# Ordering the Pool-queue prefetch of the transposed activations that share four semaphores in the MoE phase

A Trainium2 kernel in raw Bass, reviewed for correctness before it was run.

## The reference

~~~python
import numpy as np
import jax
import jax.numpy as jnp
def _softmax(x, axis=-1):
    return jax.nn.softmax(x, axis=axis)
def _gelu(x):
    return jax.nn.gelu(x, approximate=True)
def _silu(x):
    return jax.nn.silu(x)
def _sigmoid(x):
    return jax.nn.sigmoid(x)
def _layernorm(x, axis=-1, eps=1e-05):
    m = jnp.mean(x, axis=axis, keepdims=True)
    v = jnp.var(x, axis=axis, keepdims=True)
    return (x - m) / jnp.sqrt(v + eps)
def _scatter_add(tgt, idx, src, axis=0):
    return tgt.at[idx].add(src)
def _segment_sum(src, seg, n):
    return jax.ops.segment_sum(src, seg, n)
kernel_name = 'mk_seq_postln_d1_jaxref_r4_817bd3'
def setup_inputs(seed: int=0):
    np.random.seed(seed)
    _w = jnp.asarray
    def _L0_attn_setup():
        import jax, jax.numpy as jnp
        import numpy as np
        from jax import lax
        D_MODEL = 256
        D_STATE = 16
        D_CONV = 4
        EXPAND = 2
        D_INNER = D_MODEL * EXPAND
        DT_RANK = 64
        BATCH = 2
        SEQ = 1024
        DT_MIN, DT_MAX = (0.001, 0.1)
        key = jax.random.key(seed)
        ks = jax.random.split(key, 12)
        xavier = lambda k, shape: jax.random.normal(k, shape, jnp.float32) * np.float32(np.sqrt(2.0 / (shape[0] + shape[1])))
        x = jax.random.normal(ks[0], (BATCH, SEQ, D_MODEL), jnp.float32)
        in_proj_w = xavier(ks[1], (2 * D_INNER, D_MODEL))
        in_proj_b = jnp.zeros((2 * D_INNER,), jnp.float32)
        conv_w = jax.random.normal(ks[2], (D_INNER, D_CONV), jnp.float32) * 0.02
        conv_b = jnp.zeros((D_INNER,), jnp.float32)
        A_log = jnp.log(jnp.tile(jnp.arange(1, D_STATE + 1, dtype=jnp.float32)[:, None], (1, D_INNER)))
        D = jnp.ones((D_INNER,), jnp.float32)
        x_proj_w = xavier(ks[3], (DT_RANK + 2 * D_STATE, D_INNER))
        dt_proj_w = jax.random.normal(ks[4], (D_INNER, DT_RANK), jnp.float32) * np.float32(DT_RANK ** (-0.5))
        dt = jnp.exp(jax.random.uniform(ks[5], (D_INNER,), jnp.float32) * np.float32(np.log(DT_MAX) - np.log(DT_MIN)) + np.float32(np.log(DT_MIN)))
        dt_proj_b = dt + jnp.log(-jnp.expm1(-dt))
        out_proj_w = xavier(ks[6], (D_MODEL, D_INNER))
        out_proj_b = jnp.zeros((D_MODEL,), jnp.float32)
        return {'x': x, 'in_proj_w': in_proj_w, 'in_proj_b': in_proj_b, 'conv_w': conv_w, 'conv_b': conv_b, 'A_log': A_log, 'D': D, 'x_proj_w': x_proj_w, 'dt_proj_w': dt_proj_w, 'dt_proj_b': dt_proj_b, 'out_proj_w': out_proj_w, 'out_proj_b': out_proj_b}
    _L0_attn_in = _L0_attn_setup()
    def _L0_ffn_setup():
        import jax, jax.numpy as jnp
        import numpy as np
        B, S, D = (2, 512, 256)
        I = 128
        E = 16
        TOP_K = 2
        def _mlp(x, wg, wu, wd):
            return jnp.einsum('bsi,id->bsd', jax.nn.silu(x @ wg) * (x @ wu), wd)
        key = jax.random.key(seed)
        ks = jax.random.split(key, 10)
        sc_d = 1.0 / np.sqrt(D)
        sc_i = 1.0 / np.sqrt(I)
        return {'x': jax.random.normal(ks[0], (B, S, D), dtype=jnp.float32), 'gate_w': jax.random.normal(ks[1], (D, E), dtype=jnp.float32) * sc_d, 'gate_b': jnp.zeros((E,), dtype=jnp.float32), 'shared_wg': jax.random.normal(ks[2], (D, I), dtype=jnp.float32) * sc_d, 'shared_wu': jax.random.normal(ks[3], (D, I), dtype=jnp.float32) * sc_d, 'shared_wd': jax.random.normal(ks[4], (I, D), dtype=jnp.float32) * sc_i, 'experts_wg': jax.random.normal(ks[5], (E, D, I), dtype=jnp.float32) * sc_d, 'experts_wu': jax.random.normal(ks[6], (E, D, I), dtype=jnp.float32) * sc_d, 'experts_wd': jax.random.normal(ks[7], (E, I, D), dtype=jnp.float32) * sc_i}
    _L0_ffn_in = _L0_ffn_setup()
    _d = {'L0_attn_x': _L0_attn_in['x'], 'L0_attn_in_proj_w': _L0_attn_in['in_proj_w'], 'L0_attn_in_proj_b': _L0_attn_in['in_proj_b'], 'L0_attn_conv_w': _L0_attn_in['conv_w'], 'L0_attn_conv_b': _L0_attn_in['conv_b'], 'L0_attn_A_log': _L0_attn_in['A_log'], 'L0_attn_D': _L0_attn_in['D'], 'L0_attn_x_proj_w': _L0_attn_in['x_proj_w'], 'L0_attn_dt_proj_w': _L0_attn_in['dt_proj_w'], 'L0_attn_dt_proj_b': _L0_attn_in['dt_proj_b'], 'L0_attn_out_proj_w': _L0_attn_in['out_proj_w'], 'L0_attn_out_proj_b': _L0_attn_in['out_proj_b'], 'L0_ffn_gate_w': _L0_ffn_in['gate_w'], 'L0_ffn_gate_b': _L0_ffn_in['gate_b'], 'L0_ffn_shared_wg': _L0_ffn_in['shared_wg'], 'L0_ffn_shared_wu': _L0_ffn_in['shared_wu'], 'L0_ffn_shared_wd': _L0_ffn_in['shared_wd'], 'L0_ffn_experts_wg': _L0_ffn_in['experts_wg'], 'L0_ffn_experts_wu': _L0_ffn_in['experts_wu'], 'L0_ffn_experts_wd': _L0_ffn_in['experts_wd']}
    _x0 = _d['L0_attn_x']
    _d['L0_attn_x'] = jax.random.normal(jax.random.fold_in(jax.random.key(seed), 1), (4, 2048, 256), dtype=_x0.dtype)
    del _x0
    return _d
def reference(L0_attn_x, L0_attn_in_proj_w, L0_attn_in_proj_b, L0_attn_conv_w, L0_attn_conv_b, L0_attn_A_log, L0_attn_D, L0_attn_x_proj_w, L0_attn_dt_proj_w, L0_attn_dt_proj_b, L0_attn_out_proj_w, L0_attn_out_proj_b, L0_ffn_gate_w, L0_ffn_gate_b, L0_ffn_shared_wg, L0_ffn_shared_wu, L0_ffn_shared_wd, L0_ffn_experts_wg, L0_ffn_experts_wu, L0_ffn_experts_wd):
    def _L0_attn_ref(x, in_proj_w, in_proj_b, conv_w, conv_b, A_log, D, x_proj_w, dt_proj_w, dt_proj_b, out_proj_w, out_proj_b):
        import jax, jax.numpy as jnp
        import numpy as np
        from jax import lax
        D_MODEL = 256
        D_STATE = 16
        D_CONV = 4
        EXPAND = 2
        D_INNER = D_MODEL * EXPAND
        DT_RANK = 64
        BATCH = 2
        SEQ = 1024
        DT_MIN, DT_MAX = (0.001, 0.1)
        b, L, _ = x.shape
        xz = x @ in_proj_w.T + in_proj_b
        x_in, z = jnp.split(xz, 2, axis=-1)
        x_pad = jnp.pad(x_in, ((0, 0), (D_CONV - 1, 0), (0, 0)))
        x_conv = conv_b
        x_conv = sum((x_pad[:, k:k + L, :] * conv_w[None, None, :, k] for k in range(D_CONV))) + conv_b
        x_conv = jax.nn.silu(x_conv)
        x_dbl = x_conv @ x_proj_w.T
        dt_low = x_dbl[..., :DT_RANK]
        Bm = x_dbl[..., DT_RANK:DT_RANK + D_STATE]
        Cm = x_dbl[..., DT_RANK + D_STATE:]
        dt = jax.nn.softplus(dt_low @ dt_proj_w.T + dt_proj_b)
        A = -jnp.exp(A_log).T
        safe_A = jnp.where(jnp.abs(A) < 1e-06, jnp.ones_like(A), A)
        def step(h, inp):
            xt, dtt, Bt, Ct = inp
            A_bar = jnp.exp(dtt[..., None] * A)
            B_bar = (A_bar - 1.0) / safe_A * Bt[:, None, :]
            h = A_bar * h + B_bar * xt[..., None]
            y = jnp.einsum('bds,bs->bd', h, Ct) + D * xt
            return (h, y)
        xs = (jnp.swapaxes(x_conv, 0, 1), jnp.swapaxes(dt, 0, 1), jnp.swapaxes(Bm, 0, 1), jnp.swapaxes(Cm, 0, 1))
        h0 = jnp.zeros((b, D_INNER, D_STATE), x.dtype)
        _, ys = lax.scan(step, h0, xs)
        y = jnp.swapaxes(ys, 0, 1) * jax.nn.silu(z)
        return y @ out_proj_w.T + out_proj_b
    def _L0_ffn_ref(x, gate_w, gate_b, shared_wg, shared_wu, shared_wd, experts_wg, experts_wu, experts_wd):
        import jax, jax.numpy as jnp
        import numpy as np
        B, S, D = (2, 512, 256)
        I = 128
        E = 16
        TOP_K = 2
        def _mlp(x, wg, wu, wd):
            return jnp.einsum('bsi,id->bsd', jax.nn.silu(x @ wg) * (x @ wu), wd)
        router_logits = jax.nn.sigmoid(x @ gate_w + gate_b)
        expert_values, expert_indices = jax.lax.top_k(router_logits, k=TOP_K)
        expert_values = expert_values / jnp.sum(expert_values, axis=-1, keepdims=True)
        hg = jnp.einsum('bsd,edi->bsei', x, experts_wg)
        hu = jnp.einsum('bsd,edi->bsei', x, experts_wu)
        all_outputs = jnp.einsum('bsei,eid->bsed', jax.nn.silu(hg) * hu, experts_wd)
        selected = jnp.take_along_axis(all_outputs, expert_indices[..., None], axis=2)
        expert_weighted = jnp.sum(expert_values[..., None] * selected, axis=2)
        return x + _mlp(x, shared_wg, shared_wu, shared_wd) + expert_weighted
    x = L0_attn_x
    x = _layernorm(x + _L0_attn_ref(x, L0_attn_in_proj_w, L0_attn_in_proj_b, L0_attn_conv_w, L0_attn_conv_b, L0_attn_A_log, L0_attn_D, L0_attn_x_proj_w, L0_attn_dt_proj_w, L0_attn_dt_proj_b, L0_attn_out_proj_w, L0_attn_out_proj_b), axis=-1)
    x = _layernorm(x + _L0_ffn_ref(x, L0_ffn_gate_w, L0_ffn_gate_b, L0_ffn_shared_wg, L0_ffn_shared_wu, L0_ffn_shared_wd, L0_ffn_experts_wg, L0_ffn_experts_wu, L0_ffn_experts_wd), axis=-1)
    return x
_drawn_inputs = setup_inputs
def setup_inputs(seed=0):
    import zlib
    import numpy as np
    out = dict(_drawn_inputs(seed))
    spreads = {'L0_attn_in_proj_b': (0.0, 0.553),
     'L0_attn_conv_b': (0.0, 0.1),
     'L0_attn_D': (1.0, 0.6),
     'L0_attn_out_proj_b': (0.0, 0.1),
     'L0_ffn_gate_b': (0.0, 0.1)}
    factors = {'L0_attn_conv_w': 3.769,
     'L0_attn_A_log': 8.0,
     'L0_attn_x_proj_w': 8.0,
     'L0_attn_dt_proj_w': 8.0,
     'L0_attn_dt_proj_b': 8.0}
    for name, (base, spread) in spreads.items():
        noise = np.random.default_rng([zlib.crc32(name.encode()), seed]).standard_normal(out[name].shape)
        drawn = base * np.exp(spread * noise) if base else spread * noise
        out[name] = jnp.asarray(drawn.astype(out[name].dtype))
    for name, factor in factors.items():
        out[name] = (out[name] * factor).astype(out[name].dtype)
    return out
~~~

## The kernel before

This version failed with a semaphore race:

~~~text
SemaphoreRace: PE (I-11865) waits for semaphore $160 x1_t_in0 >= 16, which can be met by Pool (I-10268) (incremented it to 16) and also by Pool (I-10292) (incremented it to 64): on hardware the wait may pass after either.
~~~

Parts that the change does not touch are left out, as marked.

~~~python
from contextlib import ExitStack
import concourse.bass as bass
from concourse import mybir
F32 = mybir.dt.float32
BF16 = mybir.dt.bfloat16
U32 = mybir.dt.uint32
ALU = mybir.AluOpType
ACT = mybir.ActivationFunctionType
P = 128
T = 512
NB, L, DM = 4, 2048, 256
NW = L // T
UNITS = NB * NW
DI = 512
CH = DI // P
KT = DM // P
NS = 16
TAPS = 4
HALO = TAPS - 1
RANK = 64
TT = T // P
EPS = 1e-5
NE = 16
IF = 128
ROOT_SCALE = 0.5170210782894934
LOG1P = ((-1.2051646770627222, 0.11629121211354453), (0.5217478157878973, 0.2974565636862504),
         (-0.7402138145551652, 0.7266668451772348), (-0.04424682055460984, 0.8759711051528496))
FACTORS = len(LOG1P)
LOGS = 4 * FACTORS
NORM = 16
POOL_HC = (1, 3, 5, 7, 9, 11, 13, 15)
ITEMS = CH * NS
HS = 8
HCS = 4
LAG = 2
LEAD = 4
LATE_FROM = 13
A_AHEAD = 3
# ... lines 39 to 48 left out
def batch(unit):
# ... lines 50 to 53 left out
    return half * 2 + k if k < 2 else half * (-2) + k
def wait(eng, sem, value):
    if not isinstance(value, int) or value > 0:
        eng.wait_ge(sem, value)
ROWS = UNITS * T
TILES = ROWS // P
REGION = ROWS + P
ROUTE = 26
class Kept:
    def __init__(self, nc):
        self.stack = ExitStack()
        def sb(name, shape, dt=F32):
            return self.stack.enter_context(nc.sbuf_tensor(name, shape, dt))
# ... lines 67 to 101 left out
def mamba(nc, d):
    d["kept"] = kept = Kept(nc)
    d["x1_t"] = nc.dram_tensor("x1_t_rows", (UNITS, P, KT, T), F32, kind="Internal").ap()
    with ExitStack() as ctx:
        def sb(name, shape, dt=F32):
            return ctx.enter_context(nc.sbuf_tensor(name, shape, dt))
        def psum(name, shape):
            return ctx.enter_context(nc.psum_tensor(name, shape, F32))
        def sem(name):
            return ctx.enter_context(nc.semaphore(name))
# ... lines 112 to 193 left out
        NP, NV = CH * len(POOL_HC), CH * (NS - len(POOL_HC))
# ... lines 195 to 200 left out
        PARTS = {"x": 2, "o": 4, "c": 4, "dl": 4, "bc": 4}
        last_chunk = ITEMS - NS
        PLACE = [("t0", 29), ("t1", 32), ("lg", 34), ("pf", 46), ("x0", 0), ("x1", 2), ("x2", 4), ("x3", 6), ("o0", 8), ("o1", 12), ("c0", 16), ("c1", 20),
                 ("c2", 24), ("c3", 28), ("z3", 33), ("dl", 35), ("bc", 39), ("d0", 43), ("d1", 44), ("d2", 45), ("d3", 46)]
        LATE_C = [f"C{s}" for s in range(LATE_FROM, NS)]
        PLACE = sorted(PLACE + [(t, 1 + 2 * k) for k, t in enumerate(LATE_C)], key=lambda t: t[1])
# ... lines 207 to 209 left out
        WHERE = dict(PLACE)
# ... lines 211 to 227 left out
        PREP = ["x", "c", "dl", "bc", "d", "B", "z0", "z1", "z2"] + [f"C{s}" for s in range(LATE_FROM)]
        ROUTING = ["t0", "t1", "lg", "pf"]
        OWN = ["z3", "o"] + ROUTING + LATE_C
        FIRST = len(Plan(PREP + LATE_C, 0).tiles)
        INNER = len(Plan(PREP + OWN, 0).tiles)
        AHEAD = FIRST - len(LATE_C) - len(ROUTING) - 2
# ... lines 234 to 275 left out
        EARLY = ["w_in", "b_in"]
        SMALL = ["taps", "d_skip", "a_log", "b_conv", "b_dt"]
        LATER = ["w_x", "w_dt", "w_out", "b_out", "w_gate", "b_gate"]
        holders = dict(w_in=w_in, w_x=w_x, w_dt=w_dt, w_out=w_out, b_out=b_out, w_gate=w_gate, b_gate=b_gate, b_in=b_in, taps=taps,
                       b_conv=b_conv, d_skip=d_skip, b_dt=b_dt, a_log=a_log)
        ADD_RELU_AT = (54, 58, 63)
# ... lines 282 to 306 left out
        @block.gpsimd
        def _(pool):
            nc.gpsimd.memset(ident[:], 0.0).then_inc(zeroed, 1)
            nc.gpsimd.memset(pick[:], 0.0).then_inc(zeroed, 1)
            nc.gpsimd.memset(carry[:], 0.0).then_inc(zeroed, 1)
            nc.gpsimd.memset(halo[:], 0.0).then_inc(zeroed, 1)
            pool.wait_ge(zeroed, 4)
            nc.gpsimd.memset(ones, 1.0).then_inc(zeroed, 1)
            pool.wait_ge(zeroed, 5)
            for k, (shift, _) in enumerate(LOG1P):
                nc.gpsimd.memset(shifts[:, k:k + 1], shift).then_inc(shifts_ready, 1)
            nc.gpsimd.affine_select(out=ident[:], in_=ident[:], compare_op=ALU.not_equal, fill=1.0, base=0,
                                    pattern=[[-1, P]], channel_multiplier=1).then_inc(ident_ready, 1)
            for n, row in enumerate((0, 64, 96)):
                wait(pool, pick_ready, n)
                nc.gpsimd.affine_select(out=pick[:], in_=pick[:], compare_op=ALU.not_equal, fill=1.0, base=-row,
                                        pattern=[[-1, 2 * NS]], channel_multiplier=1).then_inc(pick_ready, 1)
            nc.gpsimd.memset(kept.tri[:], 0.0).then_inc(routing_made, 1)
            nc.gpsimd.memset(kept.full[:], 1.0).then_inc(routing_made, 1)
            nc.gpsimd.memset(kept.mask[:], 1.0).then_inc(routing_made, 1)
            pool.wait_ge(routing_made, 3)
            nc.gpsimd.memset(kept.mask[:, :, 0:1], 0.0).then_inc(routing_made, 1)
            nc.gpsimd.affine_select(out=kept.tri[:], in_=kept.tri[:], compare_op=ALU.is_ge, fill=1.0, base=0,
# ... lines 330 to 340 left out
            def make_u(u, m):
                c, s = divmod(m, NS)
                if m == 0:
                    pool.wait_ge(x_conv_ready, count(u, 2, 2))
                if c == 0:
                    made_before(pool, u, f"B{s}")
                if u[1] > 0 or m >= HS:
                    ou, om = before(u, m, HS)
                    if on_pool(om):
                        hc_wait(pool, ou, om)
                    else:
                        pool.wait_ge(scanned, count(ou, ITEMS, om + 1))
                    if on_pool(om):
                        pool.wait_ge(carried, count(ou, ITEMS, carried_by(om)))
                nc.gpsimd.tensor_tensor(h[:, m % HS], x_conv[:, u[1] % 2, c], b_rep[:, s], ALU.mult).then_inc(u_ready, 1)
            def make_hc(u, m):
                pool.wait_ge(scanned, count(u, ITEMS, m + 1))
                if m < NS:
                    made_before(pool, u, f"C{m}")
                wait(pool, summed, count(u, ITEMS, m - HCS + 1))
                nc.gpsimd.tensor_tensor(hc[:, m % HCS], h[:, m % HS], c_rep[:, m % NS], ALU.mult).then_inc(hc_pool, 1)
            def add_relu(u, c):
                n, nq = later(u), (u[1] + 1) % 2
                pool.wait_ge(softplus_step, count(n, LOGS, (c + 1) * FACTORS))
                nc.gpsimd.tensor_tensor(dt_of(nq, c), dt_of(nq, c), poly[:, c % 2], ALU.add).then_inc(dt_ready, 1)
            def unit_program(u, plan):
                for m in range(ITEMS):
                    nu, nm = after(u, m, LEAD)
                    if plan is not second and m == ITEMS - 2 * TT - 1:
                        pool.wait_ge(route, count(later(u, -1), ROUTE, 24))
                    if not (plan is last and m + LEAD >= ITEMS):
                        make_u(nu, nm)
# ... lines 373 to 383 left out
            for m in range(LEAD):
                make_u((0, 0), m)
            whole(pool, unit_program)
            if on_pool(ITEMS - 1):
                make_hc((0, UNITS - 1), ITEMS - 1)
        @block.scalar
        def _(act):
# ... lines 391 to 402 left out
            def tile(u, plan, t):
# ... lines 404 to 415 left out
                if t in ("dl", "bc"):
                    act.wait_ge(filled[bank], plan.before(t, u) + 1)
                    if t == "dl":
                        wait(act, dt_ready, count(n, CH, 0))
                        nc.scalar.activation(dt_low, work[0:RANK, bank], ACT.Copy).then_inc(emptied[bank], 1)
                    else:
# ... lines 422 to 424 left out
                if kind == "B":
                    act.wait_ge(filled[bank], plan.before(t, u) + 1)
                    wait(act, u_ready, count(n, ITEMS, c + 1 - NS))
                    nc.scalar.activation(b_rep[:, c], work[:, bank], ACT.Copy).then_inc(emptied[bank], 1)
                elif kind == "C":
# ... lines 430 to 433 left out
                elif kind == "x":
                    act.wait_ge(filled[bank], plan.before(t, u) + 1)
                    wait(act, softplus_step, count(n, LOGS, 0))
                    nc.scalar.activation(x_in[:, c, HALO:], work[:, bank], ACT.Identity,
                                         bias=b_in[:, c:c + 1]).then_inc(emptied[bank], 1)
                elif kind == "c":
                    act.wait_ge(filled[bank], plan.before(t, u) + 1)
                    if c == 0:
                        wait(act, u_ready, count(u, ITEMS, 0))
                    nc.scalar.activation(x_conv[:, nq, c], work[:, bank], ACT.Identity,
                                         bias=b_conv[:, c:c + 1]).then_inc(emptied[bank], 1)
                elif kind == "z":
                    act.wait_ge(filled[bank], plan.before(t, u) + 1)
                    wait(act, gated, count(u if c == CH - 1 else n, CH, c + 1 - CH))
                    nc.scalar.activation(gate[:, c], work[:, bank], ACT.Identity,
                                         bias=b_in[:, CH + c:CH + c + 1]).then_inc(emptied[bank], 1)
                elif kind == "d":
                    act.wait_ge(filled[bank], plan.before(t, u) + 1)
                    wait(act, a_ready, count(u, ITEMS, (c + 1) * NS if c < CH - 1 else 0))
                    if c == 0:
                        act.wait_ge(halo_moved, count(n, 2, 2))
# ... lines 455 to 461 left out
            def squared(u, f):
                n = later(u)
                c, k = divmod(f, FACTORS)
                act.wait_ge(exp_neg_ready, count(n, CH, c + 1))
                wait(act, softplus_step, count(n, LOGS, f - 1))
                nc.scalar.activation(square[:, f % 2], x_arg[:, c], ACT.Square, scale=ROOT_SCALE,
                                     bias=shifts[:, k:k + 1]).then_inc(square_ready, 1)
# ... lines 469 to 511 left out
        def _(pe):
# ... lines 513 to 515 left out
            def add_item(u, m):
                c, s = divmod(m, NS)
                if s == 0:
                    wait(pe, gated, count(u, CH, c - 1))
                    if c == 0:
                        pe.wait_ge(x_conv_ready, count(u, 2, 2))
# ... lines 522 to 526 left out
            def tile(u, plan, t, part):
                n, q, nq = later(u), u[1] % 2, (u[1] + 1) % 2
                bank = plan.bank(t)
                if part == 0:
                    wait(pe, emptied[bank], plan.before(t, u))
                out = work[:, bank]
                if t in ("t0", "t1"):
# ... lines 534 to 617 left out
        def _(dve):
# ... lines 619 to 625 left out
            def invert_a():
                V = nc.vector
# ... lines 628 to 673 left out
            def make_hc(u, m):
                if m < NS:
                    made_before(dve, u, f"C{m}")
                dve.wait_ge(scanned, count(u, ITEMS, m + 1))
                wait(dve, summed, count(u, ITEMS, m - HCS + 1))
                c, s = divmod(m, NS)
                nc.vector.scalar_tensor_tensor(out=hc[:, m % HCS], in0=h_ps[:], scalar=a_inv[:, c, s:s + 1],
                                               in1=c_rep[:, s], op0=ALU.mult,
                                               op1=ALU.mult).then_inc(hc_vector, 1)
            def make_gated(u, c):
                dve.wait_ge(summed, count(u, ITEMS, (c + 1) * NS))
                dve.wait_ge(gate_ready, count(u, 2, c // 2 + 1))
                if c == CH - KT:
                    wait(dve, x1_t_out, count(u, 16, 0))
                if c == CH - 1:
                    wait(dve, route, count(u, ROUTE, 0))
                nc.vector.tensor_tensor(y_gated[:, c], y_ps[:, c % 2], gate[:, c], ALU.mult).then_inc(gated, 1)
            def halo_in(n):
                wait(dve, halo_moved, count(n, 2, 0))
                nc.vector.tensor_scalar(x_in[:, :, 0:HALO], halo[:, batch(n)], 1.0, None, ALU.mult).then_inc(halo_moved, 1)
            def halo_out(u, plan):
# ... lines 695 to 807 left out
            def split(u, plan):
                n, nq, bank = later(u), (u[1] + 1) % 2, plan.bank("bc")
                dve.wait_ge(high_ready, count(n, 1, 1))
                wait(dve, dt_ready, count(n, CH, 0))
                nc.vector.tensor_tensor(rest[64:], work[64:, bank], parts[64:], ALU.subtract).then_inc(emptied[bank], 1)
                dve.wait_ge(emptied[bank], plan.before("bc", u) + 1)
# ... lines 814 to 816 left out
            def softplus(u, plan, f):
# ... lines 818 to 820 left out
                if k == 0:
                    wait(dve, dt_ready, count(n, CH, c - 1))
                    if c == 0:
                        dve.wait_ge(split_step, count(n, 2, 2))
# ... lines 825 to 831 left out
            GATED_AT = {20: 0, 36: 1, 52: 2}
            ROUTE_AT = {}
# ... lines 834 to 882 left out
GROUP = 4
SLOT_TILES = 2 * TILES + NE
SPARE = NE * REGION
SLOT_ROWS = SPARE + NE * P
SHARED = NE
LAST = UNITS - 1
BEHIND = 2
# ... lines 890 to 900 left out
def moe(nc, d):
    kept = d["kept"]
    with kept.stack, ExitStack() as ctx:
        def sb(name, shape, dt=F32):
            return ctx.enter_context(nc.sbuf_tensor(name, shape, dt))
        def sem(name):
            return ctx.enter_context(nc.semaphore(name))
# ... lines 908 to 912 left out
        twice = sb("twice", [P, P])
        zeros = sb("zeros", [P, DM])
        steps = sb("steps", [P, TILES])
        tile_seq = sb("tile_seq", [P, SLOT_TILES])
        region_of = sb("region_of", [P, 1])
        lane_one = sb("lane_one", [P, 1])
        x1_t = sb("x1_t", [P, UNITS, KT, T])
        mixed_rows = sb("mixed_rows", [P, 4, TT, DM])
        silu = sb("silu", [P, 2, T])
        hidden = sb("hidden", [P, 2, T])
        following = kept.following
        pad = sb("pad", [1, NE], U32)
        used_of = sb("used_of", [NE, 1])
        tiles_table = sb("tiles_table", [NE, TILES])
        tiles_of = sb("tiles_of", [NE, 1])
        tiles_bf = sb("tiles_bf", [NE, 1], BF16)
        end_of = sb("end_of", [NE, 1])
        jump_of = sb("jump_of", [NE, 1])
        past = sb("past", [NE, SLOT_TILES])
        owner_f = sb("owner_f", [1, SLOT_TILES])
        row_f = sb("row_f", [1, SLOT_TILES])
        owner = sb("owner", [1, BEHIND + SLOT_TILES], U32)
        row = sb("row", [1, SLOT_TILES + 2 * GROUP], U32)
        jump = sb("jump", [P, NE])
        used = sb("used", [P, NE])
        table = sb("table", [P, TILES, NE])
        lost = sb("lost", [P, TILES])
        result = sb("result", [P, 2, TILES], U32)
        moe_mean_var = sb("moe_mean_var", [P, 2, TT, 2])
        moe_stats = sb("moe_stats", [P, 2, TT, 6])
        moe_spread = sb("moe_spread", [P, 2, TT])
        NG = 4
        gathered = sb("gathered", [P, NG, TT, 2, DM])
        room = gathered[:].rearrange("p n t r f -> p n (t r f)")
        x_slots = room[:, 0].rearrange("p (g c f) -> p g c f", g=2, c=GROUP)
        y_slots = room[:, 1].rearrange("p (g c f) -> p g c f", g=2, c=GROUP)
        xt = room[:, 2, 0:4 * DM].rearrange("p (a f) -> p a f", a=4)
        small = room[:, 3].rearrange("p (a f) -> p a f", a=16)
        e_silu, e_hidden, e_hidden_t = small[:, 0:2], small[:, 2:4], small[:, 4:6]
        banks = ctx.enter_context(nc.psum_tensor("banks", [P, 8, T], F32))
        o_ps = banks[:, 0:2].rearrange("p a t -> p (a t)").rearrange("p (a f) -> p a f", a=TT)
        turn_ps = banks[:, 2:4]
        logits_ps = banks[:, 4, 0:TT * NE]
        ahead_ps = banks[:, 5, 0:2 * TT * NE]
        following_ps = banks[0:NE, 6, 0:P]
        end_ps = banks[0:NE, 7, 0:1]
        owner_ps = banks[0:1, 4, 256:256 + SLOT_TILES]
        row_ps = banks[0:1, 5, 256:256 + SLOT_TILES]
        xt_ps = banks[:, 0:2]
        gu_ps = banks[:, 2:4]
        ht_ps = banks[:, 4:5]
        y_ps = banks[:, 5:7]
        g_ps, u_ps = banks[:, 0:2], banks[:, 2:4]
        d_ps = [banks[:, 4 + 2 * q:6 + 2 * q].rearrange("p a t -> p (a t)").rearrange("p (a f) -> p a f", a=TT) for q in range(2)]
        experts_in = sem("experts_in")
        made = sem("moe_constants_made")
        out_made = sem("out_made")
        norm_step = sem("last_norm_step")
        std_ready = sem("last_std_ready")
        turned = sem("turned")
        x1_t_last = sem("x1_t_last")
        logits_made = sem("logits_made")
        exp_ready = sem("exp_ready")
        route = sem("last_route")
        counted = sem("counted")
        scattered = sem("last_scattered")
        spare_zeroed = sem("spare_zeroed")
        padded = sem("padded")
        following_turned = sem("following_turned")
        ends_made = sem("ends_made")
        owners_made = sem("owners_made")
        step = sem("table_step")
        x1_t_in = [sem(f"x1_t_in{q}") for q in range(4)]
        x_slots_in = [sem(f"x_slots_in{q}") for q in range(2)]
        xt_made = sem("xt_made")
        xt_ready = sem("xt_ready")
        e_up = sem("e_up")
        e_silu_ready = sem("e_silu_ready")
        e_hidden_ready = sem("e_hidden_ready")
        ht_made = sem("ht_made")
        ht_ready = sem("ht_ready")
        y_made = sem("y_made")
        y_ready = sem("y_ready")
        y_stored = [sem(f"y_stored{q}") for q in range(2)]
        up_ready = sem("up_ready")
        silu_ready = sem("silu_ready")
        hidden_ready = sem("hidden_ready")
        down_ready = sem("down_ready")
        gathered_in = [sem(f"gathered_in{q}") for q in range(NG)]
        mixed = sem("mixed")
        norm = sem("moe_norm_step")
        std = sem("moe_std_ready")
        out_stored = sem("out_stored")
        MOE_NORM = 2 * TT + 3 + TT
        MADE = 7
        LAST_NORM = 3 + 2 * TT + 2 + TT
        BODY = 2 * GROUP
        BODIES = SLOT_TILES // BODY
        PLACED, PADS_AT, OWNERS_AT, RESULTS_AT = 24, 1, 13, 27
        def tiles(eng, program):
            for c in range(BODY):
                program(0, c, c)
            with eng.Fori(1, BODIES - 1) as r:
                for c in range(BODY):
                    program(r, c, None)
            for c in range(BODY):
                program(BODIES - 1, c, (BODIES - 1) * BODY + c)
        def tile_no(r, c):
            return r * BODY + c
        block = ctx.enter_context(nc.Block())
        @block.sync
        def _(sp):
            sp.dma_start(w_up[:, 0:6], d["w_up"][:, 0:6]).then_inc(experts_in, 16)
            sp.dma_start(w_down[:], d["w_down"]).then_inc(experts_in, 16)
            sp.dma_start(w_up[:, 6:], d["w_up"][:, 6:]).then_inc(experts_in, 16)
            sp.wait_ge(made, MADE)
            sp.dma_start(d["x_rows"][SPARE:].rearrange("(s p) f -> p s f", p=P),
                         zeros[:].unsqueeze(1).to_broadcast([P, NE, DM])).then_inc(spare_zeroed, 16)
            sp.wait_ge(step, PADS_AT)
            pad_regs = [sp.alloc_register(f"pad{e}") for e in range(NE)]
            sp.load(pad_regs, pad[0:1, 0:NE])
            for reg in pad_regs:
                at = sp.snap(reg, min_val=0, max_val=SPARE - P)
                sp.dma_start(d["x_rows"][bass.ds(at, P)], zeros[:]).then_inc(padded, 16)
            sp.wait_ge(scattered, 16 * 2 * TT)
            sp.wait_ge(padded, 16 * NE)
            sp.wait_ge(spare_zeroed, 16)
            sp.wait_ge(step, OWNERS_AT)
            row_regs = [sp.alloc_register(f"row{c}") for c in range(2 * BODY)]
            def rows_of(r):
                sp.load(row_regs, row[0:1, bass.ds(r * BODY, 2 * BODY)])
                return [sp.snap(reg, min_val=0, max_val=SLOT_ROWS - P) for reg in row_regs]
            def load(rows, g):
                for c in range(GROUP):
                    sp.dma_start(x_slots[:, g, c], d["x_rows"][bass.ds(rows[g * GROUP + c], P)]).then_inc(x_slots_in[g], 16)
            def store(r, g):
                sp.wait_ge(y_ready, r * BODY + (g + 1) * GROUP)
                sp.dma_start(d["y_slots"][:, bass.ds(r * BODY + g * GROUP, GROUP)], y_slots[:, g]).then_inc(y_stored[g], 16)
            def body(r, more, begin=False):
                rows = rows_of(r)
                if begin:
                    load(rows, 0)
                    load(rows, 1)
                for g in range(2):
                    if more:
                        sp.wait_ge(xt_made, r * BODY + (g + 1) * GROUP)
                        load(rows[BODY:], g)
                    store(r, g)
            body(0, True, True)
            with sp.Fori(1, BODIES - 1) as r:
                body(r, True)
            body(BODIES - 1, False)
            for i in range(UNITS):
                sp.wait_ge(norm, (i + 1) * MOE_NORM)
                sp.dma_start(d["out"][i], mixed_rows[:, i % 4]).then_inc(out_stored, 16)
            sp.wait_ge(out_stored, 16 * UNITS)
        @block.gpsimd
        def _(pool):
            nc.gpsimd.memset(zeros[:], 0.0).then_inc(made, 1)
            nc.gpsimd.memset(lane_one[:], 1.0).then_inc(made, 1)
            nc.gpsimd.iota(steps[:], pattern=[[P, TILES]], base=0, channel_multiplier=0,
                           allow_small_or_imprecise_dtypes=True).then_inc(made, 1)
            nc.gpsimd.iota(tile_seq[:], pattern=[[1, SLOT_TILES]], base=0, channel_multiplier=0,
                           allow_small_or_imprecise_dtypes=True).then_inc(made, 1)
            nc.gpsimd.iota(region_of[:], pattern=[[0, 1]], base=0, channel_multiplier=REGION,
                           allow_small_or_imprecise_dtypes=True).then_inc(made, 1)
            nc.gpsimd.tensor_tensor(twice[:], ident[:], ident[:], ALU.add).then_inc(made, 1)
            nc.gpsimd.memset(row[:, SLOT_TILES:], 0).then_inc(made, 1)
            pool.wait_ge(route, PLACED)
            for tt in range(TT):
                for r in range(2):
                    nc.gpsimd.indirect_dma_start(d["x_rows"], bass.IndirectOffsetOnAxis(kept.place[:, r, tt:tt + 1], 0),
                                                 x_tok[:, tt], None).then_inc(scattered, 16)
            for i in range(LAST):
                pool.wait_ge(e_up, 4 + 8 * i)
                nc.gpsimd.dma_start(x1_t[:, i], d["x1_t"][i]).then_inc(x1_t_in[i % 4], 16)
            pool.wait_ge(step, RESULTS_AT)
            for q in range(2):
                pool.wait_ge(y_stored[q], 16 * BODIES)
            for t in range(TILES):
                i, tt = divmod(t, TT)
                if tt == 0 and i >= NG:
                    pool.wait_ge(mixed, (i - NG + 1) * 2 * TT)
                for r in range(2):
                    nc.gpsimd.indirect_dma_start(
                        gathered[:, i % NG, tt, r], None, d["y_rows"],
                        bass.IndirectOffsetOnAxis(result[:, r, t:t + 1], 0)).then_inc(gathered_in[i % NG], 16)
        @block.scalar
        def _(act):
            act.wait_ge(norm_step, 4 + 2 * TT)
            nc.scalar.activation(spread[:], spread[:], ACT.Sqrt).then_inc(std_ready, 1)
            act.wait_ge(turned, 1)
            nc.scalar.activation(x1_t[:, LAST, 0], turn_ps[:, 0], ACT.Copy).then_inc(x1_t_last, 1)
            act.wait_ge(logits_made, 1)
            nc.scalar.activation(kept.score[:].rearrange("p t e -> p (t e)"), logits_ps, ACT.Exp, scale=-1.0).then_inc(exp_ready, 1)
            def hidden_t(r, c, k):
                act.wait_ge(ht_made, tile_no(r, c) + 1)
                if k is None or k >= 2:
                    act.wait_ge(y_made, tile_no(r, c) - 1)
                nc.scalar.copy(e_hidden_t[:, c % 2], ht_ps[:, 0, 0:P]).then_inc(ht_ready, 1)
            def program(r, c, k):
                if k is None or k >= 2:
                    hidden_t(r, c - 2, None if k is None else k - 2)
                act.wait_ge(e_up, tile_no(r, c) + 1)
                if k is None or k >= 2:
                    act.wait_ge(e_hidden_ready, tile_no(r, c) - 1)
                nc.scalar.activation(e_silu[:, c % 2], gu_ps[:, c % 2, 0:IF], ACT.Silu).then_inc(e_silu_ready, 1)
            tiles(act, program)
            for k in (SLOT_TILES - 2, SLOT_TILES - 1):
                hidden_t(BODIES - 1, k - (BODIES - 1) * BODY, k)
            def gate(i):
                act.wait_ge(up_ready, i + 1)
                wait(act, hidden_ready, i - 1)
                nc.scalar.activation(silu[:, i % 2], g_ps[:, i % 2], ACT.Silu).then_inc(silu_ready, 1)
            def root(i):
                act.wait_ge(norm, i * MOE_NORM + 2 * TT + 2)
                nc.scalar.activation(moe_spread[:, i % 2], moe_spread[:, i % 2], ACT.Sqrt).then_inc(std, 1)
            gate(0)
            gate(1)
            for i in range(UNITS):
                if i + 2 < UNITS:
                    gate(i + 2)
                root(i)
        @block.tensor
        def _(pe):
            for tt in range(TT):
                nc.tensor.matmul(o_ps[:, tt], kept.ones[:], kept.b_out[:], start=True, stop=False)
                for c in range(CH):
                    one = nc.tensor.matmul(o_ps[:, tt], y_gated[:, c, tt * P:(tt + 1) * P], kept.w_out[:, c], start=False, stop=(c == CH - 1))
                if tt % 2 == 1:
                    one.then_inc(out_made, 1)
            pe.wait_ge(norm_step, LAST_NORM)
            for k in range(KT):
                for tt in range(TT):
                    one = nc.tensor.transpose(turn_ps[:, k, tt * P:(tt + 1) * P], x_tok[:, tt, k * P:(k + 1) * P], ident[:])
                one.then_inc(turned, 1)
            pe.wait_ge(x1_t_last, 2)
            for tt in range(TT):
                o = logits_ps[:, tt * NE:(tt + 1) * NE]
                nc.tensor.matmul(o, kept.ones[:], kept.b_gate[:], start=True, stop=False)
                for k in range(KT):
                    one = nc.tensor.matmul(o, x1_t[:, LAST, k, tt * P:(tt + 1) * P], kept.w_gate[:, k], start=False, stop=(k == KT - 1))
            one.then_inc(logits_made, 1)
            pe.wait_ge(route, 14)
            these = kept.either[:].rearrange("p t e -> p (t e)")
            nc.tensor.matmul(ahead_ps[:, 0:TT * NE], kept.tri[:], these, start=True, stop=True)
            nc.tensor.matmul(ahead_ps[:, TT * NE:], kept.full[:], these, start=True, stop=True).then_inc(counted, 1)
            pe.wait_ge(route, PLACED + 2)
            nc.tensor.transpose(following_ps, following[:], ident[:]).then_inc(following_turned, 1)
            pe.wait_ge(made, MADE)
            pe.wait_ge(step, 6)
            nc.tensor.matmul(end_ps, kept.tri[0:NE, 0:NE], tiles_bf[:], start=True, stop=True).then_inc(ends_made, 1)
            pe.wait_ge(step, 8)
            nc.tensor.matmul(owner_ps, lane_one[0:NE], past[:], start=True, stop=True)
            nc.tensor.matmul(row_ps, jump_of[:], past[:], start=True, stop=True).then_inc(owners_made, 1)
            pe.wait_ge(experts_in, 48)
            pe.wait_ge(step, OWNERS_AT)
            def turn_slots(r, c, k):
                group = c // GROUP
                if c % GROUP == 0:
                    pe.wait_ge(x_slots_in[group], (r + 1) * (16 * GROUP))
                if k is None or k >= 2:
                    pe.wait_ge(xt_ready, tile_no(r, c) - 1)
                for h in range(KT):
                    one = nc.tensor.transpose(xt_ps[:, c % 2, h * P:(h + 1) * P],
                                              x_slots[:, group, c % GROUP, h * P:(h + 1) * P], ident[:])
                one.then_inc(xt_made, 1)
            def up_slots(r, c, k, e):
                pe.wait_ge(xt_ready, tile_no(r, c) + 1)
                if k is None or k >= 2:
                    pe.wait_ge(e_hidden_ready, tile_no(r, c) - 1)
                for h in range(KT):
                    one = nc.tensor.matmul(gu_ps[:, c % 2, 0:2 * IF], xt[:, c % 4, h * P:(h + 1) * P], w_up[:, e, h], start=(h == 0), stop=(h == KT - 1))
                one.then_inc(e_up, 1)
            def turn_hidden(r, c, k):
                pe.wait_ge(e_hidden_ready, tile_no(r, c) + 1)
                if k is None or k >= 1:
                    pe.wait_ge(ht_ready, tile_no(r, c))
                nc.tensor.transpose(ht_ps[:, 0, 0:P], e_hidden[:, c % 2], ident[:]).then_inc(ht_made, 1)
            def down_slots(r, c, k, e):
                pe.wait_ge(ht_ready, tile_no(r, c) + 1)
                if k is None or k >= 2:
                    pe.wait_ge(y_ready, tile_no(r, c) - 1)
                nc.tensor.matmul(y_ps[:, c % 2, 0:DM], e_hidden_t[:, c % 2], w_down[:, e], start=True, stop=True).then_inc(y_made, 1)
            owner_regs = [pe.alloc_register(f"owner{c}") for c in range(BEHIND + BODY)]
            def load_owners(r):
                pe.load(owner_regs, owner[0:1, bass.ds(r * BODY, BEHIND + BODY)])
                return {c - BEHIND: pe.snap(reg, min_val=0, max_val=NE - 1) for c, reg in enumerate(owner_regs)}
            def body(r, k0):
                owners = load_owners(r)
                for c in range(BODY):
                    k = None if k0 is None else k0 + c
                    old = None if k0 is None else k - 2
                    if old is None or old >= 0:
                        turn_hidden(r, c - 2, old)
                    if k is None or k + 1 < SLOT_TILES:
                        if c + 1 < BODY:
                            turn_slots(r, c + 1, None if k is None else k + 1)
                        else:
                            turn_slots(r + 1, 0, None if k is None else k + 1)
                    up_slots(r, c, k, owners[c])
                    if old is None or old >= 0:
                        down_slots(r, c - 2, old, owners[c - 2])
                return owners
            turn_slots(0, 0, 0)
            body(0, 0)
            with pe.Fori(1, BODIES - 1) as r:
                body(r, None)
            owners = body(BODIES - 1, (BODIES - 1) * BODY)
            for k in (SLOT_TILES - 2, SLOT_TILES - 1):
                c = k - (BODIES - 1) * BODY
                turn_hidden(BODIES - 1, c, k)
                down_slots(BODIES - 1, c, k, owners[c])
            def up(i):
                if i < LAST:
                    pe.wait_ge(x1_t_in[i % 4], 16 * (i // 4 + 1))
                wait(pe, hidden_ready, i - 1)
                for o, at in ((g_ps, 0), (u_ps, IF)):
                    for k in range(KT):
                        one = nc.tensor.matmul(o[:, i % 2], w_up[:, SHARED, k, at:at + IF], x1_t[:, i, k], start=(k == 0), stop=(k == KT - 1))
                one.then_inc(up_ready, 1)
            def down(i):
                pe.wait_ge(hidden_ready, i + 1)
                wait(pe, mixed, (i - 1) * 2 * TT)
                for tt in range(TT):
                    at = slice(tt * P, (tt + 1) * P)
                    nc.tensor.matmul(d_ps[i % 2][:, tt], hidden[:, i % 2, at], w_down[:, SHARED], start=True, stop=False)
                    for k in range(KT):
                        one = nc.tensor.matmul(d_ps[i % 2][:, tt, k * P:(k + 1) * P], x1_t[:, i, k, at], twice[:], start=False, stop=(k == KT - 1))
                one.then_inc(down_ready, 1)
            pe.wait_ge(y_ready, SLOT_TILES)
            up(0)
            for i in range(UNITS):
                if i + 1 < UNITS:
                    up(i + 1)
                down(i)
        @block.vector
        def _(dve):
            AX = mybir.AxisListType.X
            V = nc.vector
            def norm_so_far(n):
                dve.wait_ge(norm_step, n)
            for k in range(2):
                dve.wait_ge(out_made, k + 1)
                two = x_tok[:, 2 * k:2 * k + 2]
                V.tensor_tensor(two, o_ps[:, 2 * k:2 * k + 2], two, ALU.add).then_inc(norm_step, 1)
            V.memset(spread[:], EPS).then_inc(norm_step, 1)
            for tt in range(TT):
                norm_so_far(1 + tt // 2)
                V.bn_stats(stats[:, tt], x_tok[:, tt]).then_inc(norm_step, 1)
            for tt in range(TT):
# ... lines 1264 to 1387 left out
            def gate_shared(i):
                dve.wait_ge(silu_ready, i + 1)
                dve.wait_ge(up_ready, i + 1)
                wait(dve, down_ready, i - 1)
                V.tensor_tensor(hidden[:, i % 2], silu[:, i % 2], u_ps[:, i % 2], ALU.mult).then_inc(hidden_ready, 1)
            def mix(i):
# ... lines 1394 to 1396 left out
                dve.wait_ge(gathered_in[i % NG], 16 * 2 * TT * (i // NG + 1))
                wait(dve, out_stored, 16 * (i - 3))
                for r in range(2):
                    wait(dve, mixed, i * 2 * TT + r * TT)
                    for tt in range(TT):
                        V.scalar_tensor_tensor(out=rows[:, tt], in0=gathered[:, i % NG, tt, r],
# ... lines 1403 to 1428 left out
def kernel(**inputs):
# ... lines 1430 to 1456 left out
    d = {k: nc.dram_tensor(f"in_{k}", v.shape, mybir.dt.from_np(v.dtype), kind="ExternalInput").ap()
         for k, v in laid.items()}
    d["out"] = nc.dram_tensor("out", (UNITS, P, TT, DM), F32, kind="ExternalOutput").ap()
    d["x1"] = nc.dram_tensor("x1", (UNITS, P, TT, DM), F32, kind="Internal").ap()
    d["x_rows"] = nc.dram_tensor("x_rows", (SLOT_ROWS, DM), F32, kind="Internal").ap()
    d["y_rows"] = nc.dram_tensor("y_rows", (SLOT_TILES * P, DM), F32, kind="Internal").ap()
# ... lines 1463 to 1469 left out
~~~

## The change

During the expert loop the Pool engine reloads the fifteen spilled blocks of `x1_t` from DRAM, paced by `e_up`, so that the shared expert finds them in SBUF. The blocks share four semaphores in rotation. The change makes each load wait until the previous load on the same semaphore has landed, so that increments of one semaphore arrive in a fixed order. Each PE wait in `up(i)` then stands for one particular block.

~~~diff
--- before.py
+++ after.py
@@ -1084,8 +1084,9 @@
                     nc.gpsimd.indirect_dma_start(d["x_rows"], bass.IndirectOffsetOnAxis(kept.place[:, r, tt:tt + 1], 0),
                                                  x_tok[:, tt], None).then_inc(scattered, 16)
             for i in range(LAST):
                 pool.wait_ge(e_up, 4 + 8 * i)
+                wait(pool, x1_t_in[i % 4], 16 * (i // 4))
                 nc.gpsimd.dma_start(x1_t[:, i], d["x1_t"][i]).then_inc(x1_t_in[i % 4], 16)
             pool.wait_ge(step, RESULTS_AT)
             for q in range(2):
                 pool.wait_ge(y_stored[q], 16 * BODIES)
~~~

## The check

The check is the build for the chip, then a run in the instruction-level simulator with its race detector on. The run must end, and the outputs must be finite and agree with the reference within bounds. The ways it can end:

A. it passes
B. a data race: two accesses to the same memory (SBUF, PSUM or DRAM) that nothing orders, a PSUM bank conflict among them
C. a semaphore race: a wait that different increments can meet, or an increment or clear that is not ordered with a wait and can change what the wait sees
D. deadlock or hang: instructions wait on each other for ever, whether the build finds the cycle, the simulator stops, or the run times out
E. NaN or inf turns up in an output or on the way
F. wrong values: finite, but they differ from the reference by more than the check allows
G. a read of memory that was never written or still holds another tile's data, or an access out of bounds
H. the build refuses the kernel: no space, an operand or instruction that the hardware rules do not allow, or a check of the builder such as low-precision accumulation
I. the chip stops the program with an error

## The review, before the run

**The changed semaphores.** `LAST` is 15. `x1_t_in[0]` serves i = 0, 4, 8, 12 and ends at 64; `x1_t_in[3]` serves 3, 7, 11 and ends at 48.

The new line `wait(pool, x1_t_in[i % 4], 16 * (i // 4))` asks for 0, 16, 32, 48. The helper drops the zero. At i = 4 only load 0 can have incremented, so the wait is exact; at i = 8 only loads 0 and 4 can have. The increments therefore form a chain.

`pe.wait_ge(x1_t_in[i % 4], 16 * (i // 4 + 1))` in `up(i)` now has one meaning: `>= 16` is load 0, `>= 32` is load 4. The reported race on `x1_t_in0` is closed.

**Deadlock.** The new waits depend only on loads already issued. The largest `e_up` threshold is 4 + 8·14 = 116, and `SLOT_TILES` is 2·64 + 16 = 144, so it is reached. The expert loop needs nothing that Pool issues after this point. Safe.

**Buffers behind the loads.** Each `x1_t[:, i]` has its own slot and is written once. Slot `LAST` is filled on chip and covered by `x1_t_last`. Safe.

**PSUM reuse in the tail.**
- `g_ps`/`u_ps` reuse banks 0–3 after `pe.wait_ge(y_ready, SLOT_TILES)`, then alternate under `wait(pe, hidden_ready, i - 1)`.
- `d_ps` alternates between banks 4–5 and 6–7 under `wait(pe, mixed, (i - 1) * 2 * TT)`.
- Within a bank each `tt` group ends before the next `start=True`. Safe.

**`gathered` over the expert scratch.** Pool waits for both `y_stored[q]` at 16·18. That follows the last PE reads of `x_slots`, `xt` and `small`. Safe.

**`gathered_in`.** Eight unordered gathers add 128, and DVE waits for the full total. The next gathers on that semaphore wait for `mixed` of unit i − 4, which follows that wait. Exact.

**`x_slots_in`, `y_stored`.** One semaphore per slot, and each reuse is chained through PE or DVE progress. `scattered`, `padded`, `spare_zeroed` and `experts_in` are awaited only at their totals.

**Numerics.** `twice` supplies 2·x, which matches the FFN's own residual plus the outer residual. The change alters no arithmetic.

**Least trusted: `out_stored`.** SP runs `sp.wait_ge(norm, (i + 1) * MOE_NORM)` and then stores `mixed_rows[:, i % 4]` with `.then_inc(out_stored, 16)`. All sixteen stores share this one semaphore, and SP never waits for store i before issuing store i + 1.

DVE guards the slot with `wait(dve, out_stored, 16 * (i - 3))`. In `mix(4)` this is `>= 16`. If normalisation follows mixing by zero or one unit, stores 0–3 or 0–2 respectively may be in flight by then.

The first of those to complete brings the count to 16, yet DVE needs store 0 in particular before it overwrites slot 0. Store 1 could meet the wait. The first `out_stored` wait on DVE is this one, so it cannot order stores 0 to 2 among themselves.

This has the same shape as the reported fault: several DMAs of one queue on one semaphore, and a wait for a partial count. The Trainium skill's page "DMA: Bandwidth & Descriptors" says that completion is not FIFO per issuing engine, and that two DMAs in flight on one semaphore can satisfy a wait meant for the first.

The old report concerned two DMAs of the Pool queue, so the detector does not take issue order as completion order there. The code also splits the SP semaphores `x_slots_in` and `y_stored` by slot, which suggests that SP gets no exemption. The PE wait in `up(0)` runs before `mix(4)`, so the earlier report could have hidden this one.

Two things could rescue it. The omitted DVE tail might delay normalisation by three units, which would make the count exact, but the two-slot `moe_stats` and `moe_spread` make that unlikely. The detector might also treat SP stores as ordered.

Chances: A 0.31, B 0.04, C 0.56, D 0.02, E 0.01, F 0.03, G 0.01, H 0.01, I 0.01.

Forecast: C

## The result

The version failed with a semaphore race.

~~~text
SemaphoreRace: DVE (I-12721) waits for semaphore $188 out_stored >= 16, which can be met by SP (I-10201) (incremented it to 16) and also by SP (I-10207) (incremented it to 64): on hardware the wait may pass after either.
~~~

## The repair

A later version passed the same check. Against the failing version:

~~~diff
--- before.py
+++ after.py
@@ -996,19 +996,19 @@
         y_stored = [sem(f"y_stored{q}") for q in range(2)]
         up_ready = sem("up_ready")
         silu_ready = sem("silu_ready")
         hidden_ready = sem("hidden_ready")
         down_ready = sem("down_ready")
         gathered_in = [sem(f"gathered_in{q}") for q in range(NG)]
         mixed = sem("mixed")
         norm = sem("moe_norm_step")
         std = sem("moe_std_ready")
-        out_stored = sem("out_stored")
+        out_stored = [sem(f"out_stored{q}") for q in range(4)]
         MOE_NORM = 2 * TT + 3 + TT
         MADE = 7
         LAST_NORM = 3 + 2 * TT + 2 + TT
         BODY = 2 * GROUP
         BODIES = SLOT_TILES // BODY
         PLACED, PADS_AT, OWNERS_AT, RESULTS_AT = 24, 1, 13, 27
         def tiles(eng, program):
             for c in range(BODY):
                 program(0, c, c)
@@ -1058,20 +1058,21 @@
                         sp.wait_ge(xt_made, r * BODY + (g + 1) * GROUP)
                         load(rows[BODY:], g)
                     store(r, g)
             body(0, True, True)
             with sp.Fori(1, BODIES - 1) as r:
                 body(r, True)
             body(BODIES - 1, False)
             for i in range(UNITS):
                 sp.wait_ge(norm, (i + 1) * MOE_NORM)
-                sp.dma_start(d["out"][i], mixed_rows[:, i % 4]).then_inc(out_stored, 16)
-            sp.wait_ge(out_stored, 16 * UNITS)
+                sp.dma_start(d["out"][i], mixed_rows[:, i % 4]).then_inc(out_stored[i % 4], 16)
+            for q in range(4):
+                sp.wait_ge(out_stored[q], 16 * (UNITS // 4))
         @block.gpsimd
         def _(pool):
             nc.gpsimd.memset(zeros[:], 0.0).then_inc(made, 1)
             nc.gpsimd.memset(lane_one[:], 1.0).then_inc(made, 1)
             nc.gpsimd.iota(steps[:], pattern=[[P, TILES]], base=0, channel_multiplier=0,
                            allow_small_or_imprecise_dtypes=True).then_inc(made, 1)
             nc.gpsimd.iota(tile_seq[:], pattern=[[1, SLOT_TILES]], base=0, channel_multiplier=0,
                            allow_small_or_imprecise_dtypes=True).then_inc(made, 1)
             nc.gpsimd.iota(region_of[:], pattern=[[0, 1]], base=0, channel_multiplier=REGION,
@@ -1390,19 +1391,19 @@
                 dve.wait_ge(silu_ready, i + 1)
                 dve.wait_ge(up_ready, i + 1)
                 wait(dve, down_ready, i - 1)
                 V.tensor_tensor(hidden[:, i % 2], silu[:, i % 2], u_ps[:, i % 2], ALU.mult).then_inc(hidden_ready, 1)
             def mix(i):
                 q, rows = i % 2, mixed_rows[:, i % 4]
                 at = i * MOE_NORM
                 dve.wait_ge(down_ready, i + 1)
                 dve.wait_ge(gathered_in[i % NG], 16 * 2 * TT * (i // NG + 1))
-                wait(dve, out_stored, 16 * (i - 3))
+                wait(dve, out_stored[i % 4], 16 * (i // 4))
                 for r in range(2):
                     wait(dve, mixed, i * 2 * TT + r * TT)
                     for tt in range(TT):
                         V.scalar_tensor_tensor(out=rows[:, tt], in0=gathered[:, i % NG, tt, r],
                                                scalar=best[:, r, i * TT + tt:i * TT + tt + 1],
                                                in1=d_ps[q][:, tt] if r == 0 else rows[:, tt],
                                                op0=ALU.mult, op1=ALU.add).then_inc(mixed, 1)
                 dve.wait_ge(mixed, (i + 1) * 2 * TT)
                 for tt in range(TT):
~~~

## Why

**The fault.** SP sends out the results with one semaphore for every store: `sp.dma_start(d["out"][i], mixed_rows[:, i % 4]).then_inc(out_stored, 16)`. Before each store it waits only for `norm`, never for an earlier store, so several stores may be in flight together.

DVE guards the reuse of a `mixed_rows` slot with `wait(dve, out_stored, 16 * (i - 3))`. The helper drops values of zero or less, so trips 0 to 3 do not wait. Trip 4 asks for 16, and only trip 4 asks for that value, so the reported wait is the one in `mix(4)`. It is about to overwrite `mixed_rows[:, 0]` and therefore needs store 0 to have finished.

**The arithmetic of the message.** Only SP's stores increment `out_stored`, by 16 each. An increment to 16 is thus the first in the simulated order and an increment to 64 is the fourth. The numbers I-10201 and I-10207 differ by 6. A trip makes two SP calls, a wait and a store, so 6 is three trips, which fits stores 0 and 3.

For store 3 to be a candidate, its wait for `norm` at 4 · `MOE_NORM` must be able to pass before DVE's wait does. Four stores can then be outstanding while DVE asks for the equivalent of one. Nothing makes the first 16 counts belong to store 0, so the wait is ambiguous.

The earlier version stopped at a PE wait for `x1_t_in0 >= 16`. `up(0)` asks for that value, and `up(0)` comes first in PE's shared-expert tail, on which `mix(4)` depends through `down_ready`. That report names no other wait, so the run may have ended there before this later wait was judged. The new Pool wait closed that first report, and the message about semaphore $160 does not appear again.

**The repair.**
- `out_stored` becomes four semaphores, one per slot.
- The store increments `out_stored[i % 4]`.
- DVE waits with `wait(dve, out_stored[i % 4], 16 * (i // 4))`.

For trip 4 this is `out_stored[0] >= 16`. The other increments of that semaphore come from stores 4, 8 and 12. Store 4 waits for `norm` at 5 · `MOE_NORM`. That count includes unit 4's normalisation, which works on rows that `mix(4)` writes after its wait. Store 4 therefore cannot be issued until store 0 has been awaited.

The same chain holds for `>= 32` at trip 8 and `>= 48` at trip 12. At most one store per semaphore is in flight, and each threshold has one meaning.

This is a cure and not a silencing, because DVE now really waits for the store that reads the slot it will overwrite. The final loop over `q`, which asks for 16 · 4 = 64 on each semaphore, follows from the split. The old final wait for 16 · `UNITS` = 256 was a total and was not at fault. The Pool loop with `x1_t_in` is unchanged by the repair.

**Not settled.** The message names the first and fourth increments; it does not say whether the second and third were judged candidates too. Part of DVE's normalisation is left out above, so the lag between mixing and normalising is inferred from the message. No output values of the failing version are shown.

## On a chip

The fault could do harm on a chip: DVE could pass its wait on counts from later stores and overwrite `mixed_rows[:, 0]` while store 0 still reads it, leaving values of unit 4 in the output of unit 0. This rests on the Trainium skill's page "DMA: Bandwidth & Descriptors", which says that a transfer's engines finish independently and that two DMAs in flight on one semaphore can satisfy a wait meant for the first. No chip run is shown, and how often the timing would allow it is not known.

## The review in hindsight

The review chose the right letter and named the very wait in the report. The deciding step was to stop at neither the changed line nor the old message, and to ask of the other DMA semaphores in `moe` whether a wait for a partial count could be met by a different DMA. That led to "DVE needs store 0 in particular before it overwrites slot 0. Store 1 could meet the wait."

The larger of its two estimates, that stores 0 to 3 might be in flight, agrees with the increment to 64 in the message. It also saw that the earlier stop in `up(0)` could have hidden this one.

One supporting argument was weak. That "the code also splits the SP semaphores `x_slots_in` and `y_stored` by slot" shows how other buffers were handled and is at most indirect evidence of how the detector treats SP stores. The wait in `mix` and the lack of any wait between stores were the real evidence.

## What to carry to other kernels

When a semaphore race is repaired, search the kernel for every other semaphore on which several DMAs can be in flight and which is awaited at less than its total; a run that stops at the first race says nothing about later waits. For a ring of buffers, use one semaphore per slot and check that the next DMA on it cannot be issued until the previous one has been awaited. Where a wait asks for the total of the DMAs issued so far, check that no further DMA on that semaphore can be issued before that total has been awaited, by this wait or by the engine that issues the further DMA; while several DMAs are in flight on one semaphore, a partial count does not tell which of them has landed.
